# A change to a kernel

A Trainium2 kernel in raw Bass. Each change is traced through the code before it is run; then its result is given, and at the end why.

## The inputs

The reference program's inputs, by name, type and shape:

~~~text
x: float32 [12500, 64]
src: int32 [412500]
dst: int32 [412500]
edge_weight1: float32 [412500, 1]
L0_gnn_W1: float32 [64, 64]
L0_gnn_b1: float32 [64]
L0_gnn_W2: float32 [64, 64]
L0_gnn_b2: float32 [64]
L1_gnn_eW1: float32 [129, 128]
L1_gnn_eb1: float32 [128]
L1_gnn_eW2: float32 [128, 128]
L1_gnn_eb2: float32 [128]
L1_gnn_nW1: float32 [192, 128]
L1_gnn_nb1: float32 [128]
L1_gnn_nW2: float32 [128, 64]
L1_gnn_nb2: float32 [64]
~~~

## The kernel

This version passes the check below. Parts that the changes do not touch are left out, as marked.

~~~python
import concourse.bass as bass
from concourse import mybir
from contextlib import ExitStack
import math
N_NODES = 12500
N_EDGES = 412500
P = 128
NB = 100
ROWS = NB * P
TI = 3224
LAST = N_EDGES - 127 * TI
PAD = 98 * P
EP = TI * P
ND = 99
NBK = 98
F = 64
HID = 128
NCH = 49
# ... lines 19 to 28 left out
BLK = 98
# ... lines 30 to 34 left out
SLB = 84
SLD = 72
XC = P - SLB
XP = 64
AT_D = NCH * SLB
AT_X = AT_D + 2 * SLD
SLOTS = 4608
# ... lines 42 to 48 stand in the diff
def gnn_kernel(nc, x, src, dst, ew, W1, b1, W2, b2, eW1, eb1, eW2, eb2, nW1, nb1, nW2, nb2, out):
# ... lines 50 to 55 stand in the diff
    ACT = mybir.ActivationFunctionType
    AX = mybir.AxisListType.X
    DS = bass.ds
    root = ExitStack()
    with root:
        def sem(name):
            return root.enter_context(nc.semaphore(name))
        s_mark = sem("s_mark")
        def wait_here(e, s, v):
            e.wait_ge(s, v)
            e.sem_inc(s_mark, 1)
        def hinted(e, a, b):
            return nc.Fori(a, b, engines=bass.OrderedEngineSet([e.engine]), hint_back_edge=True)
        def past(e, s, v):
            if not isinstance(v, int) or v > 0:
                e.wait_ge(s, v)
        def sbt(ctx, name, shape, dt):
            return ctx.enter_context(nc.sbuf_tensor(name, shape, dt))
        def pst(ctx, name, dt=fp32, n=None):
            return ctx.enter_context(nc.psum_tensor(name, [P, n or (512 if dt == fp32 else 1024)], dt))
# ... lines 76 to 79 left out
        rec = dram("rec", (NBK, RECS, 2), fp32)
# ... lines 81 to 94 left out
        T3bf = ACC[:, 0:BLK * W3 // 2].bitcast(bf16)
        T3b = T3bf.rearrange("p (b f) -> p b f", f=W3)
        idn = sbt(root, "idn", [P, P], fp32)
        iota = sbt(root, "iota", [P, P], fp32)
        iof1 = sbt(root, "iof1", [P, P], fp32)
        idb = sbt(root, "idb", [P, P], bf16)
        iot1 = sbt(root, "iot1", [P, 256], bf16)
        cinv = {"d": sbt(root, "cinv_d", [P, NB], fp32), "s": sbt(root, "cinv_s", [P, NB], fp32)}
        eps = sbt(root, "eps", [P, 1], fp32)
        offi = sbt(root, "offi", [P, NCH + 1], i32)
# ... lines 105 to 117 stand in the diff
        selfc = sbt(root, "selfc", [P, 2 * NCH], fp32)
        s_w = sem("s_w")
        sm = {n: sbt(root, f"ln_{n}", [P, NB], fp32) for n in ("m", "v")}
        class Norm:
            def __init__(self, name):
                self.steps, self.root, self.n = sem(f"n_{name}"), sem(f"r_{name}"), 0
            def vector(self, e, X, sq, to=None):
# ... lines 125 to 134 left out
                e.wait_ge(self.root, 1)
# ... lines 136 to 138 left out
            def scalar(self, e):
                e.wait_ge(self.steps, 5)
                e.activation(sm["m"][:, :], sm["v"][:, :], ACT.Sqrt, bias=eps[:, 0:1], scale=1.0 / F).then_inc(self.root, 1)
# ... lines 142 to 173 left out
        class Linear:
            def __init__(self, name):
                self.turned, self.copied, self.made, self.out = (sem(f"{name}_{k}") for k in ("t", "tc", "m", "o"))
# ... lines 177 to 229 left out
        s_ld, s_fill, s_c, s_pc = sem("s_ld"), sem("s_fill"), sem("s_c"), sem("s_pc")
        s_k, s_km = sem("s_k"), sem("s_km")
        st = ExitStack()
        with st:
# ... lines 234 to 242 left out
            part = sbt(st, "part", [P, NCH + 1], fp32)
# ... lines 244 to 248 left out
            with nc.Block() as block:
# ... lines 250 to 267 left out
                def _(e):
# ... lines 269 to 292 left out
                    e.tensor_scalar(ta, E["d"][:, 0:TI], 8, None, ALU.arith_shift_right).then_inc(s_k, 1)
                    e.wait_ge(s_k, 1)
                    e.scalar_tensor_tensor(kk, ta, 128.0, kk, ALU.mult, ALU.add).then_inc(s_c, 1)
# ... lines 296 to 311 left out
                def _(e):
                    e.iota(iota[:, :], pattern=[[1, P]], base=0, channel_multiplier=0,
                           allow_small_or_imprecise_dtypes=True).then_inc(s_fill, 1)
# ... lines 315 to 319 left out
                    e.affine_select(out=idn[:, :], in_=idn[:, :], compare_op=ALU.not_equal, fill=1.0, base=0,
                                    pattern=[[-1, P]], channel_multiplier=1).then_inc(s_fill, 1)
# ... lines 322 to 355 left out
        with tz:
# ... lines 357 to 359 left out
            with lx:
                X = sbt(lx, "X0", [P, NB, F], fp32)
                l_x, l_s = sem("l_x"), sem("l_s")
# ... lines 363 to 385 left out
            with p1:
# ... lines 387 to 392 left out
                vi = sbt(p1, "vi", [P, P], i32)
                sli = sbt(p1, "sli", [P, P], i32)
                dli = sbt(p1, "dli", [P, P], i32)
# ... lines 396 to 402 stand in the diff
                w3 = sbt(p1, "w3", [P, 3, P], bf16)
                OU = [sbt(p1, f"OU{n}", [P, 2, 3 * P], bf16) for n in range(5)]
                ld = sbt(p1, "ld", [P, 3, TC], fp32)
# ... lines 406 to 429 left out
                c_init, v_key, v_oh, v_rk, v_lh, v_sb, v_ld = (sem(f"c_{n}") for n in ("init", "key", "oh", "rk", "lh", "sb", "ld"))
                v_un, v_dg, v_ep, v_mx, v_gs, p_r, p_s, p_u, p_h = (sem(f"c_{n}") for n in ("un", "dg", "ep", "mx", "gs", "pr", "ps", "pu", "ph"))
                a_c, a_u, a_h, d_ld = (sem(f"c_{n}") for n in ("ac", "au", "ah", "dld"))
                a_of, a_w, v_f, p_tr, d_bk = (sem(f"c_{n}") for n in ("aof", "aw", "vf", "ptr", "dbk"))
# ... lines 434 to 438 left out
                d_st = [sem(f"c_dst{n}") for n in range(NSLOT)]
# ... lines 440 to 447 left out
                with nc.Block() as block:
                    @block.gpsimd
                    def _(e):
# ... lines 451 to 457 left out
                        e.affine_select(out=Ui[:, :], in_=Ui[:, :], compare_op=ALU.is_ge, fill=0.0, base=0,
                                        pattern=[[1, P]], channel_multiplier=-1)
                        e.affine_select(out=last[:, :], in_=last[:, :], compare_op=ALU.not_equal, fill=1.0, base=-(P - 1),
                                        pattern=[[0, P]], channel_multiplier=1).then_inc(c_init, 1)
                        def onehots(i, g):
                            if isinstance(i, int):
                                e.wait_ge(v_key, i * 2 + 3)
                                past(e, p_s, i * NGR + (g + 1 - NGR))
                            else:
                                wait_here(e, v_key, i * 2 + 3)
# ... lines 468 to 479 left out
                    def _(e):
                        reg = e.alloc_register("chunk_at")
                        def load(c):
                            e.load([reg], offi[0:1, DS(c, 1)])
                            o = e.snap(reg, min_val=0, max_val=EP - CAP)
                            e.dma_start(ld[:, :, :], pay[:, DS(o, CAP)].rearrange("c (p t) -> p c t", t=TC)).then_inc(d_ld, 16)
                        def turn(i, rank, unit):
                            if rank:
                                e.wait_ge(v_ld, i + 1)
                                load(i + 1)
                            if unit:
                                c = i - 1
                                rows(c)
                                for n in range(NPC):
                                    b = RB[n % NSLOT]
                                    e.wait_ge(a_u, c * NU + (1 + PIECE * (n + 1)))
                                    e.dma_start(adj[n][DS(c, 1), :, :].rearrange("a p w -> p (a w)"),
                                                b[:, 0, :, :].rearrange("p u w -> p (u w)").bitcast(bf16)).then_inc(d_st[n % NSLOT], 16)
                                    for h in range(2):
                                        e.dma_start(adjT[h][n * PIECE:(n + 1) * PIECE, :, DS(c, 1), :].rearrange("u p a w -> p u (a w)"),
                                                    b[halves[h], 1, :, :].bitcast(bf16)).then_inc(d_st[n % NSLOT], 16)
                        def rows(c):
                            e.wait_ge(a_w, c * NAW + 4)
                            e.dma_start(bk[:, :, DS(c * SLB, SLB)], sdr[0:BLK, :, 0:SLB]).then_inc(d_bk, 16)
# ... lines 504 to 517 stand in the diff
                        with hinted(e, 2, NCH) as i:
                            turn(i, True, True)
                        turn(NCH, False, True)
                        for n in range(NSLOT):
# ... lines 522 to 528 stand in the diff
                            v = i * NGR + g
                            b = R[g % 2]
                            e.wait_ge(v_oh, v + 1)
                            past(e, v_rk, v - 1)
                            past(e, a_c, v if g else v - 1)
# ... lines 534 to 597 left out
                        def step(i, u, before):
                            counts(i, u)
                            if u == 0 and before:
                                sums(i - 2, 47)
                                sums(i - 2, 48)
                            if u == 1 and before:
                                sums(i - 2, 49)
                                selves(i - 2)
                            if u >= 4:
                                sums(i - 1, u - 3)
                        def turn(i, rank, unit, tail, before):
                            for g in range(NGR):
                                k, us = units(i, g, unit, tail)
                                if rank:
                                    if g + 1 < NGR:
                                        ranks(i, g + 1)
                                    else:
                                        ranks(i + 1, 0)
                                for u in us[:2]:
                                    step(k, u, before)
                                if unit and g == 0:
                                    buckets(i - 1, NGR - 1)
                                if unit and g == 1:
                                    turned(i - 1)
                                if rank and g >= 2:
                                    buckets(i, g - 1)
                                for u in us[2:]:
                                    step(k, u, before)
                                if rank and g == 1:
                                    buckets(i, 0)
# ... lines 628 to 641 left out
                    def _(e):
# ... lines 643 to 650 left out
                        def record(c):
# ... lines 652 to 655 left out
                            e.activation(rct[0:BLK, :, :].rearrange("p j v -> p v j"),
                                         S[0:BLK, 0:2 * P].rearrange("p (v n) -> p v n", n=P)[:, :, SLB:P], ACT.Copy).then_inc(a_w, 1)
# ... lines 658 to 685 left out
                        def turn(i, rank, unit, tail, before):
                            for g in range(NGR):
                                k, us = units(i, g, unit, tail)
                                if rank:
                                    if g + 1 < NGR:
                                        count(i, g + 1)
                                    else:
                                        count(i + 1, 0)
                                    widen(i, g)
                                if unit and g == 1:
                                    targets(i - 1)
                                for n, u in enumerate(us):
                                    if unit and g == 0 and n == 2:
                                        record(i - 1)
                                    keep(k, u)
                                    if u == 1 and before:
                                        result(k - 2)
                                if unit and g == 0 and not us:
                                    record(i - 1)
# ... lines 705 to 710 left out
                            turn(j * 2 + 2, True, True, True, True)
                        turn(NCH, False, True, True, True)
                        turn(NCH + 1, False, False, True, True)
# ... lines 714 to 720 stand in the diff
                        e.sem_inc(v_key, 1)
                        e.memset(mg[:, :], 0.0).then_inc(v_gs, 1)
                        e.memset(E3[:, :, 3 * F:W3], 1.0)
                        def keys(i):
                            e.wait_ge(d_ld, i * 16 + 16)
                            e.wait_ge(v_key, i * 2 + 2)
                            past(e, v_oh, i * NGR)
                            e.tensor_scalar(kd[:, :], ld[:, 0, :], ddc[:, 0:1], None, ALU.subtract).then_inc(v_key, 1)
                            e.wait_ge(v_key, i * 2 + 3)
                            e.tensor_scalar(ddc[:, :], ddc[:, :], 128.0, None, ALU.add).then_inc(v_key, 1)
# ... lines 731 to 759 left out
                        def filled(i):
# ... lines 761 to 767 left out
                            e.tensor_scalar(sli[0:K, :], vi[0:K, :], 8, None, ALU.arith_shift_right).then_inc(v_f, 1)
# ... lines 769 to 777 left out
                        def parts(i):
                            e.wait_ge(a_w, i * NAW + 2)
                            e.tensor_tensor(wr[0:KEYS, :], wf[0:KEYS, :], w3[0:KEYS, 0, :], ALU.subtract).then_inc(v_f, 1)
# ... lines 781 to 783 left out
                            e.tensor_tensor(w3[0:KEYS, 2, :], wr[0:KEYS, :], w3[0:KEYS, 1, :], ALU.subtract).then_inc(v_f, 1)
# ... lines 785 to 800 left out
                        def diagonal(i):
# ... lines 802 to 807 left out
                            e.tensor_copy(TD[:, :], T3af[:, DS(c * (2 * W3), 2 * W3)]).then_inc(v_dg, 1)
# ... lines 809 to 842 left out
                        def step(i, u, before):
                            unit(i, u)
                            if u == 30:
                                counted(i - 1, 0)
                            if u == 5 and before:
                                counted(i - 2, 1)
                            if before and 6 <= u < 6 + EPI:
                                finish(i - 2, u - 6)
                            if u == 25:
                                diagonal(i)
                        def turn(i, rank, unit_, tail, before):
                            for g in range(NGR):
                                k, us = units(i, g, unit_, tail)
                                if rank and g == NGR - 4:
                                    keys(i + 1)
                                for u in us[:2]:
                                    step(k, u, before)
                                if rank:
                                    ranks(i, g)
                                early = 4 if g == 1 else 3
                                for u in us[2:early]:
                                    step(k, u, before)
                                if unit_ and g == 1:
                                    sorted_(i - 1)
                                if rank:
                                    if g == 0:
                                        payload(i)
                                    places(i, g)
                                if unit_ and g == 0:
                                    filled(i - 1)
                                if unit_ and g == 2:
                                    parts(i - 1)
                                for u in us[early:]:
                                    step(k, u, before)
# ... lines 877 to 892 left out
                        e.tensor_reduce(eq[:, 0:1], mx[:, 0:BLK], AX, ALU.max).then_inc(v_key, 1)
                        e.tensor_reduce(eq[:, 1:2], mg[:, 1:NU], AX, ALU.max).then_inc(v_key, 1)
                        e.tensor_reduce(mxd[:, :], mx[:, BLK:KEYS], AX, ALU.max).then_inc(v_key, 1)
                        e.wait_ge(v_key, nm + 3)
                        e.tensor_scalar(eq[:, 0:1], eq[:, 0:1], P + 0.5, None, ALU.is_ge).then_inc(v_key, 1)
                        e.tensor_scalar(eq[:, 1:2], eq[:, 1:2], MOST, None, ALU.is_ge).then_inc(v_key, 1)
                        e.tensor_scalar(mxd[:, :], mxd[:, :], SLD + 0.5, None, ALU.is_ge).then_inc(v_key, 1)
                        e.wait_ge(v_key, nm + 6)
                        e.tensor_tensor(flag[:, :], flag[:, :], eq[:, 0:1], ALU.add).then_inc(v_key, 1)
                        e.wait_ge(v_key, nm + 7)
                        e.tensor_tensor(flag[:, :], flag[:, :], eq[:, 1:2], ALU.add).then_inc(v_key, 1)
                        e.wait_ge(v_key, nm + 8)
                        e.tensor_tensor(flag[:, :], flag[:, :], mxd[:, :], ALU.add).then_inc(v_key, 1)
                        e.tensor_tensor(mxr[:, :], mxr[:, :], lim[:, :], ALU.is_gt).then_inc(v_key, 1)
                        e.wait_ge(v_key, nm + 10)
                        e.tensor_reduce(mxd[:, :], mxr[:, :], AX, ALU.max).then_inc(v_key, 1)
                        e.wait_ge(v_key, nm + 11)
                        e.tensor_tensor(flag[:, :], flag[:, :], mxd[:, :], ALU.add).then_inc(v_key, 1)
            fv = ExitStack()
            with fv:
                pv = pst(fv, "pv")
                with nc.Block() as block:
                    @block.tensor
                    def _(e):
                        e.wait_ge(v_key, nm + 12)
                        e.matmul(pv[:, 0:1], lhsT=onef[:, :], rhs=flag[:, :], start=True, stop=True).then_inc(c_init, 1)
                    @block.vector
                    def _(e):
                        e.wait_ge(c_init, 4)
                        e.tensor_scalar(flagi[:, :], pv[:, 0:1], 0.5, None, ALU.is_ge)
                        e.tensor_scalar(flagj[:, 0:1], pv[:, 0:1], 0.5, None, ALU.is_ge)
                        e.tensor_scalar(flagj[:, 1:2], pv[:, 0:1], 0.5, None, ALU.is_lt)
            hx = ExitStack()
            with hx:
                RG = sbt(hx, "RG", [P, NPC, PW], fp8)
                H2 = sbt(hx, "H2", [P, NB, F], fp32)
                zero = sbt(hx, "zeroh", [P, 2 * W3], bf16)
                DG = [sbt(hx, f"DGh{n}", [P, 2, P], bf16) for n in range(2)]
                TD = [sbt(hx, f"TDh{n}", [P, 2 * W3], bf16) for n in range(2)]
                scc = [sbt(hx, f"scch{n}", [P, 2], fp32) for n in range(2)]
                raw = sbt(hx, "rawh", [P, 2, W3], fp32)
# ... lines 934 to 943 stand in the diff
                    return [(halves[h], adj[n][DS(i, 1), halves[h], :].rearrange("a p w -> p (a w)")) for h in range(2)]
                def backward(i, n):
# ... lines 946 to 989 stand in the diff
                    h_v = sem(f"h_v{name}")
                    r = int(name)
                    b_g, b_p, b_l = r * NCH, r * NCH * NPC, r * NCH * 32
                    cx = ExitStack()
                    with cx:
                        ps = [pst(cx, f"hp{name}{n}") for n in range(2)]
                        with nc.Block() as block:
                            @block.sync
                            def _(e):
                                def turn(i):
                                    for n in range(NPC):
                                        past(e, h_p, i * NPC + (b_p + n + 1 - NPC))
# ... lines 1002 to 1017 stand in the diff
                                    e.wait_ge(h_e, i + (b_g + 1))
                                    e.matmul(ps[b][:, 0:2 * W], lhsT=ones[:, :], rhs=zero[:, 0:2 * W], start=True, stop=True)
                                    for n in range(NPC):
                                        wait_here(e, h_l[n], i * 32 + (b_l + 32))
                                        for k_ in range(2 * PIECE):
                                            for h in range(2):
                                                ins = e.matmul(ps[b][:, h * W:(h + 1) * W], lhsT=RG[:, n, k_ * 256 + h * P:k_ * 256 + (h + 1) * P],
                                                               rhs=tin3[:, n * 2 * PIECE + k_, 0:W], start=False, stop=True, skip_group_check=True)
                                        ins.then_inc(h_p, 1)
                                    e.wait_ge(h_d, i + (b_g + 1))
                                    for h in range(2):
                                        ins = e.matmul(ps[b][:, h * W:(h + 1) * W], lhsT=DG[b][:, h, :], rhs=TD[b][:, h * W3:h * W3 + W],
                                                       start=False, stop=True, skip_group_check=True)
                                    ins.then_inc(h_g, 1)
# ... lines 1032 to 1037 left out
                            def _(e):
# ... lines 1039 to 1059 left out
                                def finish(i, b):
# ... lines 1061 to 1066 left out
                                    if count:
                                        did(e.tensor_scalar(eq[:, :], raw[:, :, 3 * F], 1.0, None, ALU.max), i)
                                        did(e.reciprocal(eq[:, :], eq[:, :]), i)
                                        did(e.tensor_copy(cinv[k][:, DS(c * 2, 2)], eq[:, :]), i)
                                    else:
                                        did(e.tensor_copy(eq[:, :], cinv[k][:, DS(c * 2, 2)]), i)
                                    q = eq[:, :].unsqueeze(2).to_broadcast([P, 2, F])
                                    if parts is None:
                                        did(e.tensor_tensor(H2[:, DS(c * 2, 2), :], et[:, :, :], q, ALU.mult), i)
                                    else:
                                        did(e.tensor_tensor(et[:, :, :], et[:, :, :], q, ALU.mult), i)
                                        split3(lambda ins: did(ins, i), e, E3, et[:, :, :], et[:, :, :])
# ... lines 1079 to 1100 stand in the diff
                    @block.vector
                    def _(e):
                        nf = [6]
                        def link(ins):
# ... lines 1105 to 1107 left out
                        v = acc64[:, 0:BLK, :]
                        link(e.tensor_scalar(v, v, 0.0, None, ALU.max))
                        split3(link, e, T3a, v, H2[:, 0:BLK, :])
# ... lines 1111 to 1113 left out
        X = sbt(root, "X", [P, NB, F], fp32)
        WB = sbt(root, "WB", [P, HID], bf16)
        wb3 = sbt(root, "wb3", [P, 3, HID], bf16)
        wbr = sbt(root, "wbr", [P, 2, HID], fp32)
        s_wb = sem("s_wb")
        vx = ExitStack()
        with vx:
            xci = sbt(vx, "xci", [P, NX], i32)
            xsi = sbt(vx, "xsi", [P, NX], i32)
            xti = sbt(vx, "xti", [P, NX], i32)
# ... lines 1124 to 1129 stand in the diff
            with nc.Block() as block:
                @block.sync
                def _(e):
                    e.wait_ge(l_s, 13)
                    load_x(e, X, l_x)
# ... lines 1135 to 1149 stand in the diff
                    e.memset(WB[:, :], 0.0)
                    e.memset(X[:, :, :], 0.0).then_inc(l_s, 1)
                    nw = 13
# ... lines 1153 to 1158 left out
                    link(e.tensor_tensor(wbr[:, 0, :], nW["w1b"][:, :], wb3[:, 0, :], ALU.subtract))
                    link(e.tensor_copy(wb3[:, 1, :], wbr[:, 0, :]))
                    link(e.tensor_tensor(wbr[:, 1, :], wbr[:, 0, :], wb3[:, 1, :], ALU.subtract))
# ... lines 1162 to 1165 left out
                    nx = 0
                    def step(ins):
                        nonlocal nx
# ... lines 1169 to 1186 stand in the diff
                    step(e.tensor_scalar(flagj[:, 1:2], xov[:, 1:2], 0.5, None, ALU.is_lt))
        def taken(e):
            return e.value_load(flagi[0:1, 0:1], min_val=0, max_val=1)
        gx = ExitStack()
        with gx:
            g_bar, g_ld, g_st, g_v = sem("g_bar"), sem("g_ld"), sem("g_st"), sem("g_v")
            q_i, q_b, q_t, q_e, q_m, q_a = v_oh, v_rk, v_lh, v_un, p_r, p_s
            q_g, q_o, q_w = ([sem(f"g_{n}{m}") for m in range(8)] for n in "gow")
            gE = {k: sbt(gx, f"gE_{k}", [P, TI], i32) for k in "sd"}
# ... lines 1196 to 1219 left out
            with nc.Block() as block:
# ... lines 1221 to 1277 left out
                def _(e):
                    with e.If(taken(e)):
# ... lines 1280 to 1284 left out
                        for n in range(4):
                            if n == 0:
                                e.dma_start(gs[:, :], src[0:16].rearrange("(a n) -> a n", a=1)).then_inc(q_w[7], 16)
                            with e.Fori(0, G8) as j:
                                for m in range(8):
                                    wait_here(e, q_i, j * 24 + (3 * m + 3))
                                    e.indirect_dma_start(gG[:, 0:F], None, gt_h, bass.IndirectOffsetOnAxis(ap=gi[:, 0:1], axis=0)).then_inc(q_g[m], 16)
                                    e.indirect_dma_start(gA[:, :], None, gt_acc, bass.IndirectOffsetOnAxis(ap=go[:, 0:1], axis=0)).then_inc(q_o[m], 16)
                                    wait_here(e, q_a, j * 8 + (m + 1))
                                    e.indirect_dma_start(gt_acc, bass.IndirectOffsetOnAxis(ap=go[:, 0:1], axis=0), gA[:, :], None).then_inc(q_w[m], 16)
# ... lines 1295 to 1330 left out
                def _(e):
                    with e.If(taken(e)):
# ... lines 1333 to 1349 left out
                        for n, (fr, to) in enumerate(HOPS):
                            with e.Fori(0, G8) as j:
                                for m in range(8):
                                    e.wait_ge(q_w[m - 1], j * 16 + (n * G8 * 16 + 16))
                                    e.tensor_copy(gi[:, :], gE[fr][:, DS(j * 8 + m, 1)]).then_inc(q_i, 1)
                                    e.tensor_copy(go[:, :], gE[to][:, DS(j * 8 + m, 1)]).then_inc(q_i, 1)
                                    e.tensor_copy(gf[:, :], gE[to][:, DS(j * 8 + m, 1)]).then_inc(q_i, 1)
# ... lines 1357 to 1386 left out
        u_0, u_r, u_1, u_2, u_q = (sem(f"u_{n}") for n in ("0", "r", "1", "2", "q"))
        u_d = [sem(f"u_d{n}") for n in range(3)]
        u_t, u_c, u_m, u_b = lin.turned, lin.copied, lin.made, calls[0] * NG
        tx = ExitStack()
        with tx:
# ... lines 1392 to 1404 left out
            with nc.Block() as block:
                @block.sync
                def _(e):
                    with nc.allow_non_contiguous_dma(reason="34104 row numbers, once"):
                        e.dma_start(tidx[0:XT, :, :].rearrange("n b t -> n (b t)"), tix.rearrange("b t n -> n (b t)")).then_inc(o_s, 16)
# ... lines 1410 to 1414 left out
                                    Pst[g % 3][:, :, :, :].rearrange("p j c h -> p j (c h)")).then_inc(u_d[g % 3], 16)
                        e.dma_start(tab_q3.rearrange("(b p) f -> p b f", p=P)[:, g * GB:(g + 1) * GB, :],
                                    rows_q(g).rearrange("p j c h -> p j (c h)")).then_inc(u_q, 16)
# ... lines 1418 to 1424 stand in the diff
                    for g in range(NG + 1):
                        if g < NG:
                            if g >= 2:
# ... lines 1428 to 1462 left out
                def _(e):
                    norm2.vector(e, X, acc64, H1n[:, :, :])
                    for g in range(NG + 1):
                        if g < NG:
# ... lines 1467 to 1470 left out
                            e.tensor_tensor(rQ[g % 2][:, :, :], sums(pQ2, g), rows_q(g)[:, :, 0, :], ALU.subtract).then_inc(u_r, 1)
                        if g >= 1:
# ... lines 1473 to 1475 left out
                            e.tensor_tensor(rows_q(q)[:, :, 2, :], rQ[q % 2][:, :, :], rows_q(q)[:, :, 1, :], ALU.subtract).then_inc(u_2, 1)
        l_rec = [sem(f"l_rec{h}") for h in range(4)]
        l_pl = [sem(f"l_pl{n}") for n in range(2)]
        l_oh, l_ob, l_w, l_t, l_tc, l_p, l_y, l_2, l_zb, l_z, l_a, l_add = (
            sem(f"l_{n}") for n in ("oh", "ob", "w", "t", "tc", "p", "y", "2", "zb", "z", "a", "add"))
        def skewed(e, slots, ngl, turns):
            depth = max(n for slot in slots for n, _ in slot)
            def turn(i, first, last):
                for g in range(depth if last else ngl):
                    for slot in slots:
                        steps = [f(i, g - n) for n, f in slot if (g >= n or not first) and (g < n or not last)]
                        while steps:
                            steps = [x for x in steps if next(x, None)]
# ... lines 1489 to 1499 left out
        with cx:
# ... lines 1501 to 1525 left out
            l_o, l_sk, l_tr, l_r = sem("l_o"), sem("l_sk"), sem("l_tr"), sem("l_r")
            l_k = sem("l_k")
            l_sd, l_gq = ([sem(f"l_{n}{q}") for q in range(2)] for n in ("sd", "gq"))
# ... lines 1529 to 1537 left out
            def part(c, g):
# ... lines 1539 to 1547 left out
            with nc.Block() as block:
                @block.sync
                def _(e):
                    def store(i, q):
                        e.wait_ge(l_add, i * 2 + (q + 3))
                        e.dma_start(gt_agg[DS(i * (2 * P) + q * P, P), :], ao[q][:, :]).then_inc(l_o, 16)
                    def turn(i, begun):
                        for j in range(6):
                            q, n = divmod(j, 3)
                            k = i * 2 + q
                            if n == 0:
                                done(e, l_p, i, (q - 1) * GB9 - 1)
                                e.dma_start(Pb[q][:, :, :], tab_p[DS(i * (2 * P) + q * P, P), :].rearrange("p (c h) -> p c h", c=3)).then_inc(l_pl[q], 16)
                                e.dma_start(Qb[q][:, :, :], tab_q3[DS(i * (2 * P) + q * P, P), :].rearrange("p (c h) -> p c h", c=3)).then_inc(l_pl[q], 16)
                                e.dma_start(skt[q][0:NTL, :], bk[DS(k, 1), 0, :].rearrange("a (t n) -> (a t) n", n=P)).then_inc(l_sd[q], 16)
                            done(e, l_p, i, (q - 1) * GB9 + (n + 1) * GPP - 1)
                            b, t0, t1 = n, n * PWD, (n + 1) * PWD
                            s = l_rec[n]
                            if n < 2:
                                e.dma_start(sdb[b][:, :, :], bk[DS(k, 1), :, t0:t1].to_broadcast([P, 2, PWD])).then_inc(s, 16)
                            else:
                                e.dma_start(sdb[b][:, 0, :], bk[DS(k, 1), 0, t0:t1].to_broadcast([P, PWD])).then_inc(s, 16)
                                e.dma_start(sdb[b][:, 1, 0:AT_D - t0], bk[DS(k, 1), 1, t0:AT_D].to_broadcast([P, AT_D - t0])).then_inc(s, 16)
                            for r in range(3):
                                e.dma_start(WR[b][3 * r:3 * r + 3, :], wk[DS(k, 1), :, t0:t1].rearrange("a c n -> (a c) n")).then_inc(s, 16)
                            if j == 1 and begun:
                                store(i - 1, 1)
                            if j == 4:
                                store(i, 0)
# ... lines 1577 to 1641 left out
                def _(e):
                    with e.If(fits(e)):
                        e.wait_ge(l_k, 1)
                        for b in range(NBK):
                            if b >= 2:
                                e.wait_ge(l_p, (b - 1) * GB9 + OFF)
                            for t in range(NXT):
                                e.indirect_dma_start(Qx[b % 2][0:XT, t, :], None, tab_q3,
                                                     bass.IndirectOffsetOnAxis(ap=tidx[0:XT, b, t:t + 1], axis=0)).then_inc(l_gq[b % 2], 16)
# ... lines 1651 to 1653 left out
                def _(e):
                    with e.If(fits(e)):
# ... lines 1656 to 1662 left out
                        def silu_2(i, g):
# ... lines 1664 to 1667 left out
                            e.activation(part(0, g), Zb[g % 2][:, :].rearrange("p (j n) -> p j n", n=HID), ACT.Silu).then_inc(l_z, 1)
# ... lines 1669 to 1671 left out
                def _(e):
                    with e.If(fits(e)):
# ... lines 1674 to 1718 left out
                        def rest(i, g):
                            done(e, l_z, i, g)
                            e.tensor_tensor(part(1, g), Z[g % 2][:, :].rearrange("p (j n) -> p j n", n=HID), part(0, g),
                                            ALU.subtract).then_inc(l_r, 1)
# ... lines 1723 to 1734 left out
        with cx:
            x_bar, x_ld, x_st = sem("x_bar"), sem("x_ld"), sem("x_st")
# ... lines 1737 to 1765 left out
            with nc.Block() as block:
# ... lines 1767 to 1782 left out
                def _(e):
                    with e.If(spills(e)):
# ... lines 1785 to 1788 left out
                        with e.Fori(0, TI // M8) as j:
                            for m in range(M8):
                                wait_here(e, x_i, j * (3 * M8) + (3 * m + 3))
                                e.indirect_dma_start(xP[:, :], None, tab_p, bass.IndirectOffsetOnAxis(ap=xi[0][:, 0:1], axis=0)).then_inc(x_q[m], 16)
                                e.indirect_dma_start(xQ3[:, :], None, tab_q3, bass.IndirectOffsetOnAxis(ap=xi[1][:, 0:1], axis=0)).then_inc(x_q[m], 16)
# ... lines 1794 to 1964 left out
~~~

## The check

Each version is built for the chip and then run in the instruction-level simulator with its race detector on. The run must end, and the outputs must be finite and agree with the reference within bounds. A version can fail by a data race, a semaphore race, a deadlock, NaN or inf, wrong values, a read of memory that it has not written, or a refusal by the build. The simulator fills memory that was never written with NaN and refuses most reads of bytes that still belong to an earlier tile.

## Change 1, to the kernel above

~~~diff
--- before.py
+++ after.py
@@ -42,7 +42,9 @@
 NX = SLOTS - AT_X
 NXT = 3
 XT = NX // NXT
-RECS = NCH * XC + 1
+RECS = NCH * XC
+RND = NX // 8 + 1
+LEAD = 5
 RISE = 1.24
 WIDE = [min(P, 8 * math.ceil((RISE * (t + 1) + 5.5 * math.sqrt(RISE * (t + 1)) + 3) / 8)) for t in range(TC)]
 NTL = SLOTS // P
@@ -50,6 +52,7 @@
     fp32 = mybir.dt.float32
     bf16 = mybir.dt.bfloat16
     i32 = mybir.dt.int32
+    u16 = mybir.dt.uint16
     fp8 = mybir.dt.float8e4
     f32r = mybir.dt.float32r
     ALU = mybir.AluOpType
@@ -105,13 +108,12 @@
         flag = sbt(root, "flag", [P, 1], fp32)
         flagi = sbt(root, "flagi", [P, 1], i32)
         flagj = sbt(root, "flagj", [P, 2], i32)
-        idr = sbt(root, "idr", [P, 8 * NCH], fp32)
-        offs = sbt(root, "offs", [P, NX], i32)
+        found = [sbt(root, f"found{n}", [P, 8 * NCH], fp32) for n in range(3)]
         och = sbt(root, "och", [P, NX], i32)
-        over = sbt(root, "over", [P, NX, 2], fp32)
-        kbase = sbt(root, "kbase", [P, 1], fp32)
         tidx = sbt(root, "tidx", [P, NBK, NXT], i32)
-        o_r, o_i, o_v, o_f, o_g, o_s = (sem(f"o_{n}") for n in ("r", "i", "v", "f", "g", "s"))
+        o_r, o_i, o_n, o_v, o_k, o_s = (sem(f"o_{n}") for n in ("r", "i", "n", "v", "k", "s"))
+        def half(t, n, h):
+            return t.bitcast(u16).rearrange("p (n h) -> p n h", h=2)[:, 0:n, h]
         pio = sbt(root, "pio", [P, 2], fp32)
         ones = sbt(root, "ones", [P, P], bf16)
         onef = sbt(root, "onef", [P, P], fp32)
@@ -396,7 +398,6 @@
                 sdf = sbt(p1, "sdf", [P, 2, P], fp32)
                 sdr = sbt(p1, "sdr", [P, 2, P], bf16)
                 rct = sbt(p1, "rct", [P, XC, 2], fp32)
-                zrec = sbt(p1, "zrec", [P, 2], fp32)
                 mxd = sbt(p1, "mxd", [P, 1], fp32)
                 wf = sbt(p1, "wf", [P, P], fp32)
                 wr = sbt(p1, "wr", [P, P], fp32)
@@ -504,14 +505,12 @@
                             for q in range(2):
                                 e.dma_start(bk[DS(c * 2 + q, 1), :, AT_D:AT_X].rearrange("a x (r n) -> (a r) x n", n=SLD),
                                             sdr[BLK + 2 * q:BLK + 2 * q + 2, :, 0:SLD]).then_inc(d_bk, 16)
-                            e.dma_start(rec[:, DS(c * XC + 1, XC), :], rct[0:BLK, :, :]).then_inc(d_bk, 16)
+                            e.dma_start(rec[:, DS(c * XC, XC), :], rct[0:BLK, :, :]).then_inc(d_bk, 16)
                             e.wait_ge(v_f, c * NVF + 8)
                             e.dma_start(wk[:, :, DS(c * SLB, SLB)], w3[0:BLK, :, 0:SLB]).then_inc(d_bk, 16)
                             for q in range(2):
                                 e.dma_start(wk[DS(c * 2 + q, 1), :, AT_D:AT_X].rearrange("a x (r n) -> (a r) x n", n=SLD),
                                             w3[BLK + 2 * q:BLK + 2 * q + 2, :, 0:SLD]).then_inc(d_bk, 16)
-                        e.wait_ge(v_key, 2)
-                        e.dma_start(rec[:, 0:1, :].rearrange("b a v -> b (a v)"), zrec[0:BLK, :]).then_inc(o_s, 16)
                         load(0)
                         turn(0, True, False)
                         turn(1, True, True)
@@ -522,7 +521,6 @@
                             e.wait_ge(d_st[n], 48 * NCH * (2 if n < 3 else 1))
                         e.wait_ge(d_ld, 16 * (NCH + 1))
                         e.wait_ge(d_bk, NBD * NCH)
-                        e.wait_ge(o_s, 16)
                     @block.tensor
                     def _(e):
                         def ranks(i, g):
@@ -714,7 +712,6 @@
                         result(NCH - 1)
                     @block.vector
                     def _(e):
-                        e.memset(zrec[:, :], 0.0)
                         e.memset(ddc[:, :], 0.0).then_inc(v_key, 1)
                         e.memset(mxr[:, :], 0.0)
                         e.memset(mx[:, :], 0.0).then_inc(v_mx, 1)
@@ -934,10 +931,9 @@
                 et = sbt(hx, "eth", [P, 2, F], fp32)
                 eq = sbt(hx, "eqh", [P, 2], fp32)
                 E3 = sbt(hx, "E3h", [P, 2, W3], bf16)
-                recs = sbt(hx, "recs", [P, NCH * XC, 2], fp32)
-                ids = sbt(hx, "ids", [P, NCH * XC], fp32)
+                recs = sbt(hx, "recs", [P, RECS, 2], fp32)
+                keyed = [sbt(hx, f"keyed{n}", [P, RECS], fp32) for n in range(3)]
                 m8 = sbt(hx, "m8", [P, 8], fp32)
-                oid = sbt(hx, "oid", [P, NX], fp32)
                 h_l = [sem(f"h_l{n}") for n in range(NPC)]
                 h_p, h_g, h_d, h_e = (sem(f"h_{n}") for n in "pgde")
                 def forward(i, n):
@@ -946,44 +942,36 @@
                     return [(halves[h], adjT[h][DS(i, 1), :, n * PIECE:(n + 1) * PIECE, :].rearrange("a p d w -> p (a d w)")) for h in range(2)]
                 def load_recs(e):
                     e.wait_ge(o_i, 1)
-                    e.dma_start(recs[0:BLK, :, :], rec[:, 1:RECS, :]).then_inc(o_r, 16)
+                    e.dma_start(recs[0:BLK, :, :], rec[:, :, :]).then_inc(o_r, 16)
                 def clear_recs(e):
-                    e.memset(over[:, :, :], 0.0)
                     e.memset(recs[:, :, :], 0.0).then_inc(o_i, 1)
                 def number_recs(e):
-                    e.iota(ids[:, :].rearrange("p (c j) -> p c j", j=XC), pattern=[[XP, NCH], [1, XC]], base=1, channel_multiplier=0,
-                           allow_small_or_imprecise_dtypes=True)
-                    e.iota(kbase[:, :], pattern=[[0, 1]], base=0, channel_multiplier=RECS,
-                           allow_small_or_imprecise_dtypes=True).then_inc(o_i, 1)
-                def find_over(e):
-                    e.wait_ge(o_i, 2)
-                    e.wait_ge(o_r, 16)
-                    e.scalar_tensor_tensor(ids[:, :], recs[:, :, 0], 0.5, ids[:, :], ALU.is_ge, ALU.mult).then_inc(o_v, 1)
-                def next_over(e, i):
-                    wait_here(e, o_v, i * 3 - 2)
-                    e.max(out=m8[:, :], in_=ids[:, :]).then_inc(o_v, 1)
-                    wait_here(e, o_v, i * 3 - 1)
-                    e.tensor_copy(idr[:, DS(i * 8 - 8, 8)], m8[:, :]).then_inc(o_v, 1)
-                    e.match_replace(out=ids[:, :], in_to_replace=m8[:, :], in_values=ids[:, :], imm_value=0.0).then_inc(o_v, 1)
-                def over_found(e):
-                    e.wait_ge(o_v, 3 * NCH - 2)
-                    e.tensor_scalar(och[:, :], idr[:, 0:NX], -1.0, None, ALU.add).then_inc(o_v, 1)
-                    e.wait_ge(o_v, 3 * NCH - 1)
-                    e.tensor_scalar(och[:, :], och[:, :], 6, None, ALU.arith_shift_right).then_inc(o_v, 1)
-                    e.wait_ge(o_v, 3 * NCH)
-                    e.tensor_scalar(och[:, :], och[:, :], 0.0, None, ALU.max).then_inc(o_v, 1)
-                    e.wait_ge(o_v, 3 * NCH + 1)
-                    e.scalar_tensor_tensor(oid[:, :], och[:, :], float(XC - XP), idr[:, 0:NX], ALU.mult, ALU.add).then_inc(o_v, 1)
-                    e.wait_ge(o_v, 3 * NCH + 2)
-                    e.tensor_scalar(offs[:, 0:NX], oid[:, :], kbase[:, 0:1], None, ALU.add).then_inc(o_f, 1)
-                def fetch_over(e):
-                    e.wait_ge(o_f, 1)
-                    for n in range(NX):
-                        if n and n % 8 == 0:
-                            e.wait_ge(o_g, 16 * n)
-                        e.indirect_dma_start(over[0:BLK, n, :], None, rec.rearrange("b n v -> (b n) v"),
-                                             bass.IndirectOffsetOnAxis(ap=offs[0:BLK, n:n + 1], axis=0)).then_inc(o_g, 16)
-                    e.wait_ge(o_g, 16 * NX)
+                    for n in range(3):
+                        e.iota(half(keyed[n][:, :], RECS, 1).rearrange("p (c j) -> p c j", j=XC), pattern=[[8 * XP, NCH], [8, XC]],
+                               base=128, channel_multiplier=0).then_inc(o_n, 1)
+                def key_recs(e, k):
+                    n = k // 2
+                    if k == 0:
+                        e.wait_ge(o_n, 3)
+                        e.wait_ge(o_r, 16)
+                    if k % 2 == 0:
+                        part = recs[:, :, 0] if n == 0 else half(recs[:, :, :].rearrange("p n v -> p (n v)"), 2 * RECS, 2 - n).rearrange("p (n v) -> p n v", v=2)[:, :, 1]
+                        e.tensor_copy(half(keyed[n][:, :], RECS, 0), part).then_inc(o_k, 1)
+                    else:
+                        e.wait_ge(o_k, k)
+                        e.scalar_tensor_tensor(keyed[n][:, :], recs[:, :, 0], 0.5, keyed[n][:, :], ALU.is_ge, ALU.mult).then_inc(o_k, 1)
+                def next_over(e, n, k):
+                    b = (0, 3 * (NCH - LEAD), 3 * (2 * NCH - 1 - LEAD))[n]
+                    if isinstance(k, int):
+                        past(e, o_v, k * 3 + b)
+                        e.max(out=m8[:, :], in_=keyed[n][:, :]).then_inc(o_v, 1)
+                        e.wait_ge(o_v, k * 3 + (b + 1))
+                    else:
+                        wait_here(e, o_v, k * 3 + b)
+                        e.max(out=m8[:, :], in_=keyed[n][:, :]).then_inc(o_v, 1)
+                        wait_here(e, o_v, k * 3 + (b + 1))
+                    e.tensor_copy(found[n][:, DS(k * 8, 8)], m8[:, :]).then_inc(o_v, 1)
+                    e.match_replace(out=keyed[n][:, :], in_to_replace=m8[:, :], in_values=keyed[n][:, :], imm_value=0.0).then_inc(o_v, 1)
                 def dense(name, mat, tin, k, count, parts):
                     W = W3 if count else 3 * F
                     tin3 = tin.rearrange("p (b f) -> p b f", f=W3)
@@ -1002,16 +990,14 @@
                                         for part, v in mat(i, n):
                                             e.dma_start(RG[part, n, :].bitcast(bf16), v).then_inc(h_l[n], 16)
                                 turn(0)
+                                if r == 0:
+                                    load_recs(e)
                                 with e.Fori(1, NCH) as i:
                                     turn(i)
-                                if r == 0:
-                                    load_recs(e)
                             @block.gpsimd
                             def _(e):
                                 if r == 0:
                                     number_recs(e)
-                                if r == 2:
-                                    fetch_over(e)
                             @block.tensor
                             def _(e):
                                 def turn(i, b):
@@ -1079,22 +1065,26 @@
                                         did(e.tensor_copy(parts[:, DS(c * (2 * W3), 2 * W3)], E3[:, :, :].rearrange("p h w -> p (h w)")), i)
                                 seen = NV - 4
                                 diagonal(0, 0)
-                                if r == 1:
-                                    find_over(e)
                                 def turn(i, b):
                                     nonlocal seen
                                     seen = 0
                                     diagonal(i, b)
                                     finish(i, 1 - b)
-                                    if r == 1:
-                                        next_over(e, i)
-                                with e.Fori(0, NCH // 2) as j:
+                                    if r == 0 and isinstance(i, int) and 2 <= i < 8:
+                                        key_recs(e, i - 2)
+                                    if r == 0 and (not isinstance(i, int) or i >= LEAD):
+                                        next_over(e, 0, i - LEAD)
+                                    if r:
+                                        next_over(e, r, i - 1)
+                                early = 4 if r == 0 else 0
+                                for j in range(early):
+                                    turn(j * 2 + 1, 1)
+                                    turn(j * 2 + 2, 0)
+                                with e.Fori(early, NCH // 2) as j:
                                     turn(j * 2 + 1, 1)
                                     turn(j * 2 + 2, 0)
                                 seen = 0
                                 finish(NCH, 0)
-                                if r == 1:
-                                    over_found(e)
                 dense("0", backward, T3bf, "s", True, None)
                 linear("a", H2, nW["W1s"], add_bias("b1s"))
                 with nc.Block() as block:
@@ -1124,6 +1114,7 @@
             xsb = sbt(vx, "xsb", [P, NX], bf16)
             xw3 = sbt(vx, "xw3", [P, 3, NX], bf16)
             xwr = sbt(vx, "xwr", [P, NX], fp32)
+            xwf = sbt(vx, "xwf", [P, NX], fp32)
             xov = sbt(vx, "xov", [P, 2], fp32)
             pov = pst(vx, "pov")
             x_v = sem("x_v")
@@ -1135,15 +1126,15 @@
                     e.wait_ge(l_s, 18)
                     for n in range(3):
                         e.dma_start(WB[3 * n:3 * n + 3, :], wb3[0:3, n, :]).then_inc(s_wb, 16)
-                    e.wait_ge(x_v, 9)
+                    e.wait_ge(x_v, 13)
                     e.dma_start(tix.rearrange("b t n -> b (t n)"), xti[0:BLK, :]).then_inc(o_s, 16)
                     e.dma_start(bk[:, 0, AT_X:SLOTS], xsb[0:BLK, :]).then_inc(o_s, 16)
                     e.dma_start(wk[:, :, AT_X:SLOTS], xw3[0:BLK, :, :]).then_inc(o_s, 16)
                     e.wait_ge(s_wb, 48)
-                    e.wait_ge(o_s, 64)
+                    e.wait_ge(o_s, 48)
                 @block.tensor
                 def _(e):
-                    e.wait_ge(x_v, 10)
+                    e.wait_ge(x_v, 14)
                     e.matmul(pov[:, 0:1], lhsT=onef[:, :], rhs=xov[:, 0:1], start=True, stop=True).then_inc(x_v, 1)
                 @block.vector
                 def _(e):
@@ -1169,18 +1160,23 @@
                         nx += 1
                         ins.then_inc(x_v, 1)
                         e.wait_ge(x_v, nx)
-                    step(e.tensor_copy(xci[:, :], over[:, :, 0]))
+                    e.wait_ge(o_v, 3 * (3 * NCH - 2 - LEAD))
+                    step(e.tensor_copy(xci[:, :], half(found[0][:, :], NX, 0)))
                     step(e.tensor_scalar(xsi[:, :], xci[:, :], 8, None, ALU.arith_shift_right))
                     step(e.tensor_copy(xsb[:, :], xsi[:, :]))
                     step(e.tensor_scalar(xci[:, :], xci[:, :], 255, None, ALU.bitwise_and))
+                    step(e.tensor_copy(och[:, :], half(found[0][:, :], NX, 1)))
+                    step(e.tensor_scalar(och[:, :], och[:, :], 9, None, ALU.arith_shift_right))
                     step(e.scalar_tensor_tensor(xti[:, :], och[:, :], 256.0, xci[:, :], ALU.mult, ALU.add))
-                    step(e.tensor_copy(xw3[:, 0, :], over[:, :, 1]))
-                    step(e.tensor_tensor(xwr[:, :], over[:, :, 1], xw3[:, 0, :], ALU.subtract))
+                    step(e.tensor_copy(half(xwf[:, :], NX, 1), half(found[1][:, :], NX, 0)))
+                    step(e.tensor_copy(half(xwf[:, :], NX, 0), half(found[2][:, :], NX, 0)))
+                    step(e.tensor_copy(xw3[:, 0, :], xwf[:, :]))
+                    step(e.tensor_tensor(xwr[:, :], xwf[:, :], xw3[:, 0, :], ALU.subtract))
                     step(e.tensor_copy(xw3[:, 1, :], xwr[:, :]))
                     step(e.tensor_tensor(xw3[:, 2, :], xwr[:, :], xw3[:, 1, :], ALU.subtract))
-                    step(e.tensor_scalar(xov[:, 0:1], idr[:, NX:NX + 1], 0.5, None, ALU.is_ge))
-                    e.wait_ge(x_v, 11)
-                    nx = 11
+                    step(e.tensor_scalar(xov[:, 0:1], found[0][:, NX:NX + 1], 0.0, None, ALU.is_gt))
+                    e.wait_ge(x_v, 15)
+                    nx = 15
                     step(e.tensor_copy(xov[:, 1:2], flagi[:, :]))
                     step(e.tensor_tensor(xov[:, 1:2], xov[:, 1:2], pov[:, 0:1], ALU.add))
                     step(e.tensor_scalar(flagj[:, 0:1], xov[:, 1:2], 0.5, None, ALU.is_ge))
@@ -1418,7 +1414,7 @@
                     for n in range(3):
                         e.wait_ge(u_d[n], 16 * ((NG - n + 2) // 3))
                     e.wait_ge(u_q, 16 * NG + 16)
-                    e.wait_ge(o_s, 80)
+                    e.wait_ge(o_s, 64)
                 @block.tensor
                 def _(e):
                     e.wait_ge(norm2.steps, 8)
~~~

### Trace

1. Hunks in order.
 - Constants: `RECS` loses its zero row; `RND` and `LEAD` are new.
 - Root: `idr`, `offs`, `over`, `kbase` go; `found[3]` and `half` come; `o_f`, `o_g` give way to `o_n`, `o_k`.
 - p1: `zrec`, its memset, DMA and two waits go; `rec` is indexed from 0.
 - hx: `ids`, `oid` go; `keyed[3]` comes.
 - Record functions: three `iota`s, `key_recs`, `next_over(e, n, k)`.
 - `dense`: `load_recs` is earlier, `fetch_over` is gone, and eight turns are unrolled for r == 0.
 - vx: `xwf`, new steps, `x_v` 9/10/11 becomes 13/14/15, and `o_s` 64 becomes 48; in a later block `o_s` 80 becomes 64.

2. Sizes. `XC` = 128 - 84 = 44, so `RECS` = 49·44 = 2156. `AT_X` = 4116 + 144 = 4260, so `NX` = 348. The store `rec[:, DS(c * XC, XC), :]` covers 0..43 at c = 0, 1056..1099 at c = 24 and 2112..2155 at c = 48, exactly the new extent. `rec` has NBK = 98 rows, matching `recs[0:BLK]`. Nothing is out of bounds.

3. Removed waits. `e.wait_ge(v_key, 2)` went with the `zrec` DMA, the reader of the `zrec` memset. The next sync work, `load(0)`, reads `offi`, made in an earlier block, and writes `ld`, whose reader waits on `d_ld`. The memset fed neither. `v_key` increments do not change.

4. `o_s`. The p1 increment of 16 is gone. Three stores in vx reach 48, matched by `wait_ge(o_s, 48)`. The `tidx` load adds 16, matched by 64. Both totals agree.

5. Key format. The iota writes the high halves of `keyed`: 128 + 512c + 8j. The first is 128, the middle c = 24, j = 20 is 12576, the last is 24576 + 344 + 128 = 25048. As fp32 high halves, 128 is exponent 1 and 25048 is exponent 195. Could a low half make a NaN or a subnormal? No: the exponent sits entirely in the high half and stays in 1..195. Keys differ in the high half, so values are distinct whatever the low 16 bits are. Multiplying by 1.0 keeps all bits and by 0 gives 0.

6. Is the iota operand legal? It is an SBUF u16 view of step 2, viewed as 49×44, on GpSimd, whose cores read and write SBUF. It omits `allow_small_or_imprecise_dtypes`, which the fp32 iotas carry. The values are exact integers that fit 16 bits. The Trainium skill does not say which dtypes the builder takes here; a small risk remains, and no printed line refuses it.

7. Low halves. For n = 0, fp32 `recs[:, :, 0]` converts to u16. Later code splits it with `>> 8` and `& 255`; with the slot kept as a number up to 128, it is below 65536. For n = 1 the view takes h = 1 of word v = 1, the weight's high half; for n = 2, h = 0. u16 through the fp32 datapath is exact below 2^24. Rows 98..127 of `recs` are zeroed by the memset, so their keys become 0.

8. Order in `key_recs`, at i = 2..7 for k = 0..5. k = 0 waits `o_n` ≥ 3 and `o_r` ≥ 16. k = 1, 3, 5 wait `o_k` ≥ 1, 3, 5 after their copies. The first `max` on `keyed[0]` is at i = 5, after `key_recs(3)` waited `o_k` ≥ 3, covering the STT of k = 1 (value 2). Does `keyed[0]` therefore risk a stale read? It does not. `keyed[1]`'s STT is value 4, covered by `o_k` ≥ 5 at i = 7. `keyed[2]`'s STT is value 6, with no direct `o_k` wait; its first `max` is in r == 2, after waits on much later DVE increments and after two dense blocks have ended. ACT and DVE queues are strict FIFO, so completion of those later DVE instructions lies after it.

9. `next_over` counts. r = 0: i = 5..48, k = 0..43, 44 rounds, `o_v` ends at 132. Round 0 has wait value 0, skipped by `past`; then `max` makes 1, wait 1, copy and replace make 3; round 1 waits 3. The hardware loop begins at j = 4, i = 9, k = 4, wait 12: four rounds were done at i = 5..8, which is 12. Last: k = 43 waits 129 and ends at 132.
 r = 1: b = 132, k = 0..47, ends 276. r = 2: b = 3·(98 - 1 - 5) = 276, ends 420. The vx wait is 3·(147 - 2 - 5) = 420. All agree, and `m8` is rewritten only after both its readers have counted.

10. Extents of `found`. Each has 392 columns. n = 0 writes 0..351, and index NX = 348 is read for overflow, inside. n = 1, 2 write 0..383; 0..347 are read. Every read column has a writer.

11. `load_recs` moved. On sync, `turn(0)` has wait values n + 1 - NPC ≤ 0, so it passes at once; then `wait_ge(o_i, 1)`. The caller of `clear_recs` is left out, so its place cannot be checked; `o_i` now gets 1 from it and only 1 is awaited. The vector engine needs `o_r` at i = 2, while sync issues the load ahead of the looped turns, so no printed cycle forms.

12. Unrolled turns. `diagonal` and `finish` already receive plain ints in `diagonal(0, 0)` and `finish(NCH, 0)`. Parity holds: j = 3 ends with turn(8, 0), j = 4 starts with turn(9, 1). `seen = 0` is set per turn.

13. vx steps: xci 1, xsi 2, xsb 3, and 4, och copy 5, shift 6, xti 7, xwf high 8, low 9, xw3[0] 10, xwr 11, xw3[1] 12, xw3[2] 13, xov 14, matmul 15. Waits at 13, 14, 15 match. Shift by 9: (128 + 8j) ≤ 472 < 512, so it yields c. An empty slot gives 0 in every half, hence weight 0. `xwf` has both halves written before step 10. Descending order is the same for the three lists, so halves pair up.

14. Space. Root changes by +4704 - 5748, hx by +17248 - 1392, about +14.8 KB net during `dense`. The total cannot be formed, as `ACC`, `T3a` and the weights are partly hidden. The sizes seen (H2 25.6 KB, recs 17.2 KB, keyed 25.9 KB) show no overrun.

15. Weighing. No counted place fails. The riskiest new access is the first `max` on `keyed[0]`, closed by `wait_ge(o_k, k)` with k = 3. What stays open is builder acceptance of the u16 iota and the unseen space total. The forecast is a pass.

Verdict before the run: it passes the check (chance of passing: 77 in 100).

### Result

The version passed the check. It also gave the right result on a Trainium2 chip.

## Why change 1 passed

A near version failed with a semaphore race:

~~~text
SemaphoreRace: SP (I-10449) waits for semaphore $102 o_i >= 1, which can be met by Pool (I-10522) (incremented it to 1) and also by Pool (I-10522) (incremented it to 1), Pool (I-10523) (incremented it to 2), Pool (I-10524) (incremented it to 4): on hardware the wait may pass after either.
~~~

From that version to this one:

~~~diff
--- before.py
+++ after.py
@@ -112,5 +112,5 @@
         och = sbt(root, "och", [P, NX], i32)
         tidx = sbt(root, "tidx", [P, NBK, NXT], i32)
-        o_r, o_i, o_v, o_k, o_s = (sem(f"o_{n}") for n in ("r", "i", "v", "k", "s"))
+        o_r, o_i, o_n, o_v, o_k, o_s = (sem(f"o_{n}") for n in ("r", "i", "n", "v", "k", "s"))
         def half(t, n, h):
             return t.bitcast(u16).rearrange("p (n h) -> p n h", h=2)[:, 0:n, h]
@@ -949,9 +949,9 @@
                     for n in range(3):
                         e.iota(half(keyed[n][:, :], RECS, 1).rearrange("p (c j) -> p c j", j=XC), pattern=[[8 * XP, NCH], [8, XC]],
-                               base=128, channel_multiplier=0).then_inc(o_i, 1)
+                               base=128, channel_multiplier=0).then_inc(o_n, 1)
                 def key_recs(e, k):
                     n = k // 2
                     if k == 0:
-                        e.wait_ge(o_i, 4)
+                        e.wait_ge(o_n, 3)
                         e.wait_ge(o_r, 16)
                     if k % 2 == 0:
~~~

The change moves `load_recs(e)` from after the sync loop to just after `turn(0)`. Its `e.wait_ge(o_i, 1)` must mean that `e.memset(recs[:, :, :], 0.0)` is finished before the DMA fills `recs`.

The near version put `.then_inc(o_i, 1)` on the three iotas too. Its message names `o_i >= 1` on SP, and Pool I-10522, I-10523 and I-10524 taking the count to 1, 2 and 4. These are likely the iotas, with the memset counted elsewhere. An iota could then satisfy the wait while the memset was unfinished; a late memset could wipe loaded records. That damage is not run.

Here the iotas increment `o_n`, and `key_recs` waits `e.wait_ge(o_n, 3)`, their full total. Among printed lines only the memset increments `o_i`, and only `load_recs` waits on it. The rule behind the message: a wait must not be satisfiable by an increment that it does not count and that is ordered neither after the wait nor after the increments it counts.

The kernel before the change also shared `o_i`: memset plus one increment from the iotas, `find_over` waiting for 2. There `load_recs` stood after all turns of the loop, whose `h_p` waits likely put the memset far earlier; its caller is left out.

The trace in hindsight. Step 11 decided it: "`o_i` now gets 1 from it and only 1 is awaited". It states the right count but never asks what the earlier load would risk if the iotas shared that semaphore. Step 15 names the first `max` on `keyed[0]` as riskiest, while the near version broke at the `o_i` wait.



Step 11 rests on the left-out caller of `clear_recs`. Step 7 guesses that the slot stays at or below 128. Step 14 cannot form the space total. The result settles the builder's acceptance of the u16 iota, left open in steps 6 and 15, and the space.

To carry over. When a load is moved earlier and waits for a clear through a semaphore, check that no unordered increment from another producer can satisfy that wait. Give independent producers separate semaphores, or wait for the full total.
